# A change to a kernel

A Trainium2 kernel in raw Bass. Each change is traced through the code before it is run; then its result is given, and at the end why.

## The inputs

From the reference program:

~~~python
kernel_name = 'mk_flamingo_gated_d2_seqx_r8_ba0e2f'
~~~

The reference program's inputs, by name, type and shape:

~~~text
x: float32 [8, 56, 128]
ctx_1024: float32 [8, 1500, 128]
g_xattn: float32 [2]
g_ffn: float32 [2]
L0_ffn_w_q: float32 [128, 1024]
L0_ffn_keys: float32 [8, 32, 2, 64]
L0_ffn_w_down: float32 [8192, 128]
L0_ffn_w_up: float32 [8192, 128]
L1_xattn_Wq: float32 [128, 128]
L1_xattn_bq: float32 [128]
L1_xattn_Wk: float32 [128, 128]
L1_xattn_bk: float32 [128]
L1_xattn_Wv: float32 [128, 128]
L1_xattn_bv: float32 [128]
L1_xattn_Wo: float32 [128, 128]
L1_xattn_bo: float32 [128]
L1_ffn_W_router: float32 [128, 8]
L1_ffn_b_router: float32 [8]
L1_ffn_W1: float32 [8, 128, 512]
L1_ffn_b1: float32 [8, 512]
L1_ffn_W2: float32 [8, 512, 128]
L1_ffn_b2: float32 [8, 128]
~~~

## The kernel

This version passes the check below. Parts that the changes do not touch are left out, as marked.

~~~python
from contextlib import ExitStack
import concourse.bass as bass
from concourse import mybir
ALU = mybir.AluOpType
ACT = mybir.ActivationFunctionType
AX_X = mybir.AxisListType.X
F32 = mybir.dt.float32
BF16 = mybir.dt.bfloat16
I32 = mybir.dt.int32
U32 = mybir.dt.uint32
P = 128
BIG = 1.0e20
EPS = 1.0e-5
def view(ap, dims, offset=0):
    return bass.AP(tensor=ap.tensor, offset=ap.offset + offset, ap=[list(ap.ap[0])] + dims)
def build_gated_layers(nc, x, ctx_in, g_xattn, g_ffn, w_q, keys, w_tab, Wq, bq, Wk, bk, Wv, bv, Wo, bo,
                       W_router, b_router, W1, b1, W2, b2, out, stage=9):
    NB, NJ, D = x.shape
    NI = ctx_in.shape[1]
    TOK = NB * NJ
    LB = P // NB
    C = 100
    NS = NI // C
    assert NS * C == NI and NS < LB and D == P
    BS = LB * (NJ + NS - 2)
    STEPS = NJ + NS - 1
    PADJ = NS - 1
    JW = NJ + PADJ
    SLOT = C + 1
    PIECE = 500
    NPIECE = NI // PIECE
    SPP = PIECE // C
    TB = 5
    NTB = STEPS // TB
    assert NTB * TB == STEPS
    RING = 4
    DT_STEPS = PIECE // C
    JQ = NS * D + 3 * NS * NJ
    NHK, NK = keys.shape[0], keys.shape[1]
    FOLD = w_q.shape[1]
    NH = 16
    DH = D // NH
    HQ = NH * NJ
    NCH = -(-NI // P)
    VT, VTW = NH // 2, 2 * DH + 1
    VW = VT * VTW
    UNITS = NH // 2 * NPIECE
    PRODUCTS = ((0, 0), (0, 1), (0, 2), (1, 0), (1, 1), (2, 0))
    NPR = len(PRODUCTS) * 2 * DH
    KPIECE = 375
    KPB = NI // KPIECE
    NKP = NB * KPB
    EARLY = 12
    assert KPIECE * KPB == NI and 2 * (NKP - EARLY) <= NJ - 1
    BESIDE = [3] * 8 + [2] * (NCH * NB)
    assert 3 * 8 == UNITS and 2 * NCH == UNITS
    MAXROW_AT = 10
    NE, F = W1.shape[0], W1.shape[2]
    FC = F // P
    TT = TOK // 4
    with ExitStack() as ctx:
        def sb(name, shape, dt=F32):
            return ctx.enter_context(nc.sbuf_tensor(name, shape, dt))
        def sem(name):
            return ctx.enter_context(nc.semaphore(name))
        banks = ctx.enter_context(nc.psum_tensor("banks", [P, 8, 512], F32))
        ps = [banks[:, i, :] for i in range(8)]
        ctxT = sb("ctxT", [P, NB * NI])
        N_DIST, N_NAT, N_JUMP, N_R = NB * BS + P, RING * NS * D, NJ * C, (STEPS + 1) * SLOT
        arena = sb("arena", [P, N_DIST + N_NAT + N_JUMP + N_R])
        o_nat, o_jump, o_R = N_DIST, N_DIST + N_NAT, N_DIST + N_NAT + N_JUMP
        dist = arena[0:C, 0:N_DIST]
        nat = arena[0:C, o_nat:o_jump].rearrange("c (r s d) -> c r s d", r=RING, s=NS)
        jump = arena[:, o_jump:o_R]
        R = arena[:, o_R:]
        N_B = TB * C
        work = sb("work", [P, 10 * N_B + TB * SLOT])
        mring = work[:, 0:2 * N_B]
        dts = work[:, 2 * N_B:4 * N_B]
        wk = [[work[:, (4 + 3 * a + i) * N_B:(5 + 3 * a + i) * N_B] for i in range(3)] for a in range(2)]
        gate = work[:, 10 * N_B:]
        taken = 0
        def later(rows, n, dt=F32):
            nonlocal taken
            words = n if dt == F32 else -(-n // 2)
            ap = work[0:rows, taken:taken + words]
            taken += words
            assert taken <= 10 * N_B + TB * SLOT
            return ap if dt == F32 else ap.bitcast(dt)
# ... lines 90 to 101 left out
        key_parts = nc.dram_tensor("key_parts", (NB, 3, P, NI), BF16, kind="Internal").ap()
        query_parts = nc.dram_tensor("query_parts", (3, P, 2 * TOK), BF16, kind="Internal").ap()
        meanw = sb("meanw", [P, P])
        ones = sb("ones", [P, P])
        blk = sb("blk", [P, P])
        first = sb("first", [P, NB])
# ... lines 108 to 110 left out
        lmask = sb("lmask", [P, 4])
        twice = sb("twice", [P, C * 2])
        rowc2 = sb("rowc2", [C, NS])
        acc = sb("acc", [P, NJ])
        e_last = sb("e_last", [P, 1])
        hops = sb("hops", [P, 2, STEPS + 1])
        shf = sb("shf", [P, STEPS + 1])
        zt = mring[:, 0:NB * (NJ + 1)].rearrange("p (b j) -> p b j", b=NB)
        EB = work[0:C, 7 * N_B:7 * N_B + NB * (NJ + 1)].rearrange("c (b j) -> c b j", b=NB)
        Pm = R[0:C, 0:2 * NS * 2 * NJ].rearrange("c (r s n) -> c r s n", r=2, s=NS)
        U = work[:, 8 * N_B:8 * N_B + NB // 2 * D].rearrange("p (t d) -> p t d", d=D)
        o_am = 8 * N_B + NB // 2 * D
        A_RING = 6
        Am = work[0:C, o_am:o_am + A_RING * 2 * NJ].rearrange("c (a n) -> c a n", a=A_RING)
# ... lines 125 to 138 left out
        wqT = R[:, o_fold + 2 * FOLD:o_fold + 3 * FOLD]
        keyT = sb("keyT", [P, FOLD // 2])
        fold = sb("fold", [P, FOLD // 2])
# ... lines 142 to 153 left out
        KPW = NH // 2 * NI // 2
        kp_words = [ctxT[:, 0:KPW], ctxT[:, KPW:2 * KPW], arena[:, 0:KPW]]
        KP = [w.bitcast(BF16).rearrange("p (m i) -> p m i", m=NH // 2) for w in kp_words]
        assert KPW <= N_DIST
        QP = arena[:, o_att + 2 * HQ:o_att + 6 * HQ].bitcast(BF16).rearrange(
            "p (m b n) -> p m b n", m=NH // 2, b=NB)
        Qm = Pt.rearrange("p r n -> p (r n)")[:, 0:2 * TOK]
# ... lines 161 to 165 left out
        QS = later(P, 3 * 2 * TOK, BF16).rearrange("p (x n) -> p x n", x=3)
# ... lines 167 to 173 left out
        OAB = QS.rearrange("p x n -> p (x n)").bitcast(F32)[:, 0:2 * TOK].rearrange("p (a n) -> p a n", a=2)
# ... lines 175 to 199 left out
        s_nat2 = [sem(f"nat_again{b}") for b in range(NB)]
        s_pool = sem("pool_done")
        s_const = sem("constants_done")
        s_dve = sem("dve_done")
        s_act = sem("act_done")
        s_xT = sem("xT_transposed")
        s_xTe = sem("xT_copied")
# ... lines 207 to 227 left out
        s_where = sem("where_to_ready")
        s_jump = sem("jumps_ready")
        s_carry = sem("carries_ready")
        s_desk = sem("last_columns_deskewed")
        s_desk2 = sem("first_columns_deskewed")
        s_hit = sem("hit_ready")
        s_hop = sem("hop_ready")
        s_z = sem("hops_placed")
        s_eb = sem("hops_spread")
        s_ebc = sem("hops_spread_copied")
# ... lines 238 to 249 left out
        s_ks = sem("keys_split")
        s_kd = [sem(f"key_parts_stored{r}") for r in range(4)]
        s_kpl = [sem(f"key_parts_loaded{r}") for r in range(3)]
        s_am = sem("path_starts_ready_by_gpsimd")
        s_amv = sem("path_starts_ready_by_dve")
        s_pm = sem("path_masks_ready")
        s_qs = sem("queries_split")
        s_qd = sem("query_parts_stored")
        s_qp = sem("query_parts_laid")
        s_one = sem("ones_rows_ready")
        s_keyz = sem("key_tiles_zeroed")
        s_keys = sem("keys_loaded")
        s_foldT = sem("fold_inputs_transposed")
        s_foldc = sem("fold_inputs_copied")
        s_fold = sem("keys_folded")
        s_fold_sb = sem("folded_keys_copied")
# ... lines 266 to 310 left out
        s_fc = sem("output_copied")
        R_slot = lambda k, n, lo, cnt: view(R[:, :], [[SLOT, n], [1, cnt]], k * SLOT + lo)
        block = ctx.enter_context(nc.Block())
        @block.sync
        def _(sp):
            sp.dma_start(x_tok[:, :, :], x.rearrange("b j d -> (b j) d").rearrange("(t p) d -> p t d", t=4)
                         ).then_inc(s_x, 16)
# ... lines 318 to 326 left out
            for b in range(RING):
                sp.wait_ge(s_ct, NPIECE * (b + RING + 1))
                sp.wait_ge(s_sq, b + RING + 1)
                sp.dma_start(nat[:, b, :, :], ctx_in[b].rearrange("(s c) d -> c s d", c=C)
                             ).then_inc(s_nat2[b], 16)
            sp.wait_ge(s_dt, NTB * TB // DT_STEPS)
            for b in range(RING, NB):
                o = (b - RING) * NS * D
                sp.dma_start(dist[:, o:o + NS * D].rearrange("c (s d) -> c s d", d=D),
                             ctx_in[b].rearrange("(s c) d -> c s d", c=C)).then_inc(s_nat2[b], 16)
            sp.wait_ge(s_carry, 1)
            for lo, hi, s_d in ((NJ // 2, NJ, s_desk), (0, NJ // 2, s_desk2)):
                for s in range(LB):
                    sp.dma_start(view(jump[s:P - LB + s + 1:LB, :], [[1, (hi - lo) * C]], lo * C).rearrange(
                                     "p (j c) -> p j c", c=C),
                                 view(R[s:P - LB + s + 1:LB, :], [[SLOT, hi - lo], [1, C]], (lo + s) * SLOT + 1)
                                 ).then_inc(s_d, 16)
            sp.wait_ge(s_keyz, 1)
            sp.dma_start(wq_sb[:, :], w_q[:, :]).then_inc(s_keys, 16)
            kv = keys.rearrange("(m a) k p f -> a p k m f", a=2)
# ... lines 347 to 354 left out
            for g in range(VT):
                q, half = 32 * (g % 4), g // 4
                sp.dma_start(WoAB[q:q + r, half, :], Wo[G * g:G * g + r, :]).then_inc(s_w, 16)
                sp.dma_start(bvAB[q:q + r, half:half + 1], bv[G * g:G * g + r].rearrange("(d a) -> d a", a=1)
                             ).then_inc(s_w, 16)
            sp.dma_start(Wr[:, :], W_router[:, :]).then_inc(s_w, 16)
            sp.dma_start(brB[:, :], bass.AP(tensor=b_router.tensor, offset=0, ap=[[0, TT], [1, NE]])
                         ).then_inc(s_w, 16)
            sp.dma_start(b2s[:, :], b2.rearrange("e d -> d e"), allow_slow_non_contiguous=True).then_inc(s_w, 16)
            sp.dma_start(b1s[:, :], b1.rearrange("e (c p) -> p (e c)", p=P), allow_slow_non_contiguous=True
                         ).then_inc(s_w, 16)
            def load_key_parts(b):
                for c, (kx, _) in enumerate(PRODUCTS):
                    sp.dma_start(KP[b % 3][2 * DH * c:2 * DH * (c + 1), :, :],
                                 key_parts[b, kx].rearrange("(m r) i -> r m i", r=2 * DH)
                                 ).then_inc(s_kpl[b % 3], 16)
            for r in range(4):
                sp.wait_ge(s_kd[r], 16 * NKP // 4)
            sp.wait_ge(s_vc, NCH // 4 * NB)
            for b in range(2):
                load_key_parts(b)
            sp.wait_ge(s_qs, 1)
            sp.dma_start(query_parts.rearrange("x p n -> p x n"), QS).then_inc(s_qd, 16)
            sp.wait_ge(s_qd, 16)
            for c, (_, qx) in enumerate(PRODUCTS):
                sp.dma_start(QP[2 * DH * c:2 * DH * (c + 1), :, :, :].rearrange("r m b n -> r m (b n)"),
                             query_parts[qx].rearrange("(m r) n -> r m n", r=2 * DH)).then_inc(s_qp, 16)
            sp.wait_ge(s_otok, 4)
            load_key_parts(2)
# ... lines 384 to 394 left out
        def _(pool):
            n = 0
            def done(ins):
                nonlocal n
                n += 1
                ins.then_inc(s_pool, 1)
# ... lines 401 to 431 left out
            def where_to(k):
                pool.wait_ge(s_sgn, k + 1)
                nc.gpsimd.tensor_tensor(three(wk[k % 2][2][:, :]), view(twice1[:, :], [[0, TB], [1, C]]),
                                        three(wk[k % 2][0][:, :]), ALU.add).then_inc(s_where, 1)
            for k in range(NTB):
                if k >= 1:
                    where_to(k - 1)
                pool.wait_ge(s_scan, TB * (k + 1))
                if k >= 2:
                    pool.wait_ge(s_jump, k - 1)
# ... lines 442 to 444 left out
                nc.gpsimd.tensor_tensor(
                    three(wk[k % 2][1][:, :]), R_slot(t + 1, TB, 0, C),
                    three(mring[:, (k % 2) * TB * C:(k % 2 + 1) * TB * C]), ALU.subtract).then_inc(s_jin, 1)
            where_to(NTB - 1)
            for n in range(NKP + 1):
                if n == EARLY + 4:
                    pool.wait_ge(s_desk, 16 * LB)
                    pool.wait_ge(s_desk2, 16 * LB)
                    nc.gpsimd.memset(keyn, 0.0).then_inc(s_keyz, 1)
                if n < NKP:
                    pool.wait_ge(s_kev, n + 1)
# ... lines 456 to 462 left out
            s_t = s_tabs
            done2 = lambda ins: ins.then_inc(s_t, 1)
            pool.wait_ge(s_lane32, 1)
            done2(nc.gpsimd.tensor_scalar(mk[:, 0:1], l32[:, :], float(DH), None, ALU.is_lt))
            done2(nc.gpsimd.tensor_scalar(mk2[:, :], l32[:, :], float(2 * DH), None, ALU.is_lt))
            pool.wait_ge(s_t, 2)
            done2(nc.gpsimd.tensor_tensor(mk[:, 1:2], mk2[:, :], mk[:, 0:1], ALU.subtract))
            done2(nc.gpsimd.tensor_scalar(mku[:, :], mk2[:, :], -1.0, 1.0, ALU.mult, ALU.add))
            done2(nc.gpsimd.memset(bvAB[:, :], 0.0))
            pool.wait_ge(s_ebc, 1)
            for i in range(NB // 2 * NS):
                g, s = i // NS, i % NS
                if i % 2 == 0:
                    continue
                if i >= A_RING:
                    pool.wait_ge(s_pm, i - A_RING + 1)
                nc.gpsimd.tensor_scalar(
                    Am[:, i % A_RING, :].rearrange("c (b j) -> c b j", j=NJ), EB[:, 2 * g:2 * g + 2, 0:NJ],
                    rowc2[:, s:s + 1], None, ALU.is_le).then_inc(s_am, 1)
            pool.wait_ge(s_uT, 1)
            for r in range(4):
                pool.wait_ge(s_kd[r], 16 * NKP // 4)
            nc.gpsimd.iota(kiota, [[0, 2 * NHK], [1, NK]], base=-NK, channel_multiplier=0,
                           allow_small_or_imprecise_dtypes=True)
# ... lines 487 to 524 left out
        def _(act):
# ... lines 526 to 536 left out
            def dist_of(b):
                act.wait_ge(s_d2, b + 1)
                nc.scalar.activation(view(dist[:, :], [[JW, NS], [1, NJ]], b * BS + PADJ),
                                     dtmp[:, :].rearrange("c (s j) -> c s j", j=NJ), ACT.Sqrt
                                     ).then_inc(s_dist, 1)
# ... lines 542 to 554 left out
            def lane_distances(q):
                act.wait_ge(s_dt, q + 1)
                if q >= 2:
                    act.wait_ge(s_scan, DT_STEPS * (q - 1))
                nc.scalar.activation(dts[:, (q % 2) * PIECE:(q % 2 + 1) * PIECE], ps[q % 2][:, 0:PIECE],
                                     ACT.Copy).then_inc(s_dtc, 1)
            lane_distances(0)
            lane_distances(1)
            for k in range(NTB):
# ... lines 564 to 566 left out
                act.wait_ge(s_jin, 2 * k + 1)
                nc.scalar.activation(h[:, :], h[:, :], ACT.Sign, scale=-1.0).then_inc(s_act, 1)
                act.wait_ge(s_act, 2 * k + 1)
                nc.scalar.activation(h[:, :], h[:, :], ACT.Relu).then_inc(s_sgn, 1)
                act.wait_ge(s_jin, 2 * k + 2)
                nc.scalar.activation(g[:, :], g[:, :], ACT.Copy, scale=1.0e14, bias=1.0).then_inc(s_act, 1)
            act.wait_ge(s_jump, NTB)
            act.wait_ge(s_wk, 16 * 4)
            for n in range(NKP + 2):
                if n < NKP:
                    act.wait_ge(s_kp, n + 1)
                    if n >= 3:
# ... lines 579 to 585 left out
                if 1 <= n <= NKP:
                    m = n - 1
                    act.wait_ge(s_kr, n)
                    nc.scalar.activation(kq[:, m % 4, 1, :], kf[:, m % 3, :], ACT.Copy).then_inc(s_k2, 1)
                if n >= 2:
                    m = n - 2
                    act.wait_ge(s_ks, n - 1)
                    i = m % KPB * KPIECE
                    act.dma_start(key_parts[m // KPB, :, :, i:i + KPIECE].rearrange("x p i -> p x i"),
                                  kq[:, m % 4, :, :]).then_inc(s_kd[m % 4], 16)
            act.wait_ge(s_foldT, 1)
            nc.scalar.activation(wqT[:, 0:FOLD // 2], ps[1], ACT.Copy)
            nc.scalar.activation(wqT[:, FOLD // 2:], ps[2], ACT.Copy)
            nc.scalar.activation(keyT[:, :], ps[7], ACT.Copy).then_inc(s_foldc, 1)
            for half in range(2):
                act.wait_ge(s_ex, 2 * half + 2)
                for par in range(2):
                    nc.scalar.activation(U[64 * par:64 * par + NJ, 2 * half:2 * half + 2, :],
                                         ps[6 + half][64 * par:64 * par + NJ, 0:2 * D].rearrange(
                                             "p (t d) -> p t d", d=D), ACT.Copy).then_inc(s_u, 1)
                if half == 0:
                    act.wait_ge(s_fold, 1)
                    nc.scalar.activation(fold[:, :], ps[1], ACT.Copy).then_inc(s_fold_sb, 1)
            def deviation(k):
                act.wait_ge(s_var, k + 1)
                nc.scalar.activation(rstd[:, :], ps[0][:, 0:TOK], ACT.Sqrt, bias=epsc[:, 0:1]).then_inc(s_std, 1)
            deviation(1)
            act.wait_ge(s_xnk, 1)
# ... lines 614 to 635 left out
                def maxima_rows(b):
                    act.wait_ge(s_nmt, b + 1)
                    nc.scalar.activation(QP[NPR:NPR + 3, :, b, :], maxrows[b % 2], ACT.Copy).then_inc(s_nmc, 1)
                def head_sums(b):
                    act.wait_ge(s_pv, NCH * (b + 1))
                    if b >= 1:
                        act.wait_ge(s_ob, b)
                    nc.scalar.activation(Osb.rearrange("p a m q -> p (a m q)"), ps[6 + b % 2][:, 0:4 * NJ], ACT.Copy
                                         ).then_inc(s_oc, 1)
# ... lines 645 to 663 left out
                def hidden(i):
                    act.wait_ge(s_h, i + 1)
                    if i >= 4:
                        act.wait_ge(s_yu, i - 3)
                    nc.scalar.activation(hT[:, i % 4, :], ps[5 + i % 2][:, 0:TOK], ACT.Relu, bias=b1s[:, i:i + 1]
                                         ).then_inc(s_hc, 1)
# ... lines 670 to 691 left out
        def _(ve):
            n = 0
            def link(ins):
                nonlocal n
                n += 1
                ins.then_inc(s_dve, 1)
                ve.wait_ge(s_dve, n)
            nc.vector.memset(meanw[:, :], 1.0 / D)
            nc.vector.memset(ones[:, :], 1.0)
            nc.vector.memset(epsc[:, :], EPS)
            nc.vector.memset(e_last[:, :], 2.0 * (NI - 1))
            nc.vector.memset(view(dist[:, :], [[BS, NB], [JW, NS], [1, PADJ]]), BIG)
            nc.vector.memset(view(dist[:, :], [[BS, NB], [1, BS - NS * JW]], NS * JW), BIG)
            nc.vector.memset(dist[:, NB * BS:NB * BS + P], BIG)
            link(nc.vector.memset(gate[:, :], 1.0))
            nc.vector.memset(pad0[:, :], 0.0).then_inc(s_const, 1)
            ve.wait_ge(s_pool, 6)
            link(nc.vector.tensor_scalar(lane_i[:, :], pidx[:, :], LB - 1, None, ALU.bitwise_and))
            link(nc.vector.tensor_copy(lane[:, :], lane_i[:, :]))
            link(nc.vector.tensor_scalar(lane_i[:, :], pidx[:, :], 31, None, ALU.bitwise_and))
            nc.vector.tensor_copy(l32[:, :], lane_i[:, :]).then_inc(s_lane32, 1)
            ve.wait_ge(s_lane32, 1)
# ... lines 714 to 726 left out
            ve.wait_ge(s_dve, n)
            nc.vector.tensor_scalar(twice1[:, :], view(twice[:, :], [[2, C]]), -1.0, None, ALU.add
                                    ).then_inc(s_const, 1)
            def layernorm(k):
                ve.wait_ge(s_mean, k + 1)
                link(nc.vector.tensor_tensor(xc[:, :], xT[:, :], ps[0][:, 0:TOK], ALU.subtract))
                nc.vector.tensor_tensor(xsq[:, :], xc[:, :], xc[:, :], ALU.mult).then_inc(s_cen, 1)
                ve.wait_ge(s_std, k + 1)
                link(nc.vector.reciprocal(rstd[:, :], rstd[:, :]))
                nc.vector.tensor_tensor(xnT[:, :], xc[:, :], rstd[:, :], ALU.mult).then_inc(s_xn, 1)
                ve.wait_ge(s_xn, k + 1)
# ... lines 738 to 742 left out
            def d2_of(b):
                ve.wait_ge(s_dot, b + 1)
                ve.wait_ge(s_ab, b + 1)
                if b >= 1:
                    ve.wait_ge(s_dist, b)
                for part, (lo, hi) in enumerate(((0, 8), (8, NS))):
                    bank = ps[4 + 2 * (b % 2) + part]
                    last = nc.vector.tensor_tensor(dtmp[:, lo * NJ:hi * NJ], bank[0:C, 0:(hi - lo) * NJ],
                                                   absum[:, b % 2, lo * NJ:hi * NJ], ALU.add)
                link(last)
                nc.vector.tensor_scalar(dtmp[:, :], dtmp[:, :], 0.0, None, ALU.max).then_inc(s_d2, 1)
# ... lines 754 to 763 left out
            def memory_layer():
# ... lines 765 to 784 left out
                def down(t):
                    ve.wait_ge(s_gath[t], 16 * NHK)
                    link(nc.vector.tensor_tensor(pr, gath[:, t, :, 0:D], x_tok[:, t, :].unsqueeze(1).broadcast_to(
                        [TT, NHK, D]), ALU.mult))
                    nc.vector.tensor_reduce(hcol[:, t, :], pr, AX_X, ALU.add).then_inc(s_hcol, 1)
                    ve.wait_ge(s_hcol, t + 1)
                def up(t):
                    ve.wait_ge(s_gelu, t + 1)
                    link(nc.vector.tensor_tensor(hcol[:, t, :], hcol[:, t, :], score[:, t, :], ALU.mult))
                    link(nc.vector.tensor_tensor(pr, gath[:, t, :, D:], hcol[:, t, :].unsqueeze(2).broadcast_to(
                        [TT, NHK, D]), ALU.mult))
                    nc.vector.tensor_reduce(x_tok[:, t, :], view(prod[0:TT, :], [[1, D], [D, NHK]]), AX_X, ALU.add
                                            ).then_inc(s_otok, 1)
                    ve.wait_ge(s_otok, t + 1)
# ... lines 799 to 804 left out
                nc.vector.scalar_tensor_tensor(out=xT[:, :], in0=ps[0][:, 0:TOK], scalar=gt[:, 2:3],
                                               in1=xT[:, :], op0=ALU.mult, op1=ALU.add).then_inc(s_xr, 1)
                ve.wait_ge(s_xr, 2)
            def attention_layer():
# ... lines 809 to 811 left out
                q1 = ps[1][:, 0:TOK].rearrange("p (b q) -> p b q", q=NJ)
                nc.vector.tensor_scalar(q4[:, :, 0, :], q1, cols[:, 0:1], hm[:, 0:1], ALU.add, ALU.mult)
                link(nc.vector.tensor_scalar(q4[:, :, 1, :], q1, cols[:, 0:1], hm[:, 1:2], ALU.add, ALU.mult))
                link(nc.vector.tensor_copy(QS[:, 0, :], Qm))
                link(nc.vector.tensor_tensor(Qm, Qm, QS[:, 0, :], ALU.subtract))
                link(nc.vector.tensor_copy(QS[:, 1, :], Qm))
                nc.vector.tensor_tensor(QS[:, 2, :], Qm, QS[:, 1, :], ALU.subtract).then_inc(s_qs, 1)
                def reduce_scores(b, u):
                    k = b * UNITS + u
                    ve.wait_ge(s_s1, k + 1)
                    nc.vector.tensor_reduce(mx3[:, b % 2, u // NPIECE, u % NPIECE:u % NPIECE + 1],
                                            ps[k % (6 if b == 0 else 2)][0:2 * NJ, 0:PIECE], AX_X, ALU.max
                                            ).then_inc(s_mx, 1)
# ... lines 825 to 863 left out
                def chained(ins):
                    nonlocal n
                    n += 1
                    ins.then_inc(s_dve, 1)
# ... lines 868 to 934 left out
            def jumps(k):
                t = k * TB
                h, g, w = wk[k % 2]
                ve.wait_ge(s_act, 2 * k + 2)
                link(nc.vector.tensor_tensor(g[:, :], g[:, :], h[:, :], ALU.is_gt))
                ve.wait_ge(s_where, k + 1)
                nc.vector.tensor_tensor(R_slot(t, TB, 1, C), g[:, :].rearrange("p (t c) -> p t c", c=C),
                                        w[:, :].rearrange("p (t c) -> p t c", c=C), ALU.mult).then_inc(s_jump, 1)
# ... lines 943 to 976 left out
                                         shf[:, 0:STEPS - 1].unsqueeze(2), lmask[:, 0:1], None, ALU.mult))
            for k in range(NTB):
                v = R[:, k * TB * SLOT:(k + 1) * TB * SLOT]
                last = nc.vector.tensor_tensor_scan(v, gate[:, :], v, 0.0, ALU.mult, ALU.max)
            last.then_inc(s_carry, 1)
            nc.vector.memset(zt, 0.0)
            nc.vector.memset(U, 0.0)
            ve.wait_ge(s_desk, 16 * LB)
            for j in range(NJ - 1, 0, -1):
                if j < NJ - 1:
                    ve.wait_ge(s_hop, NJ - 1 - j)
                if j == NJ // 2 - 1:
                    ve.wait_ge(s_desk2, 16 * LB)
                e = e_last[:, 0:1] if j == NJ - 1 else ps[4][:, j + 1:j + 2]
                nc.vector.scalar_tensor_tensor(
                    out=mring[:, 6 * C:8 * C].rearrange("p (c k) -> p c k", k=2),
                    in0=twice[:, :].rearrange("p (c k) -> p c k", k=2), scalar=e,
                    in1=view(jump[:, :], [[1, C], [0, 2]], j * C),
                    op0=ALU.is_equal, op1=ALU.mult, accum_out=acc[:, j:j + 1]).then_inc(s_hit, 1)
            ve.wait_ge(s_hop, NJ - 1)
            nc.vector.tensor_tensor(zt[:, :, 1:NJ], ps[4][:, 1:NJ].unsqueeze(1).broadcast_to([P, NB, NJ - 1]),
                                    first[:, :].unsqueeze(2).broadcast_to([P, NB, NJ - 1]), ALU.mult)
            nc.vector.tensor_scalar(zt[:, :, NJ:NJ + 1], first[:, :].unsqueeze(2), 2.0 * (NI - 1), None, ALU.mult
                                    ).then_inc(s_z, 1)
            ve.wait_ge(s_eb, 1)
            nc.vector.tensor_copy(EB[:, :, :], ps[5][0:C, 0:NB * (NJ + 1)].rearrange(
                "c (b j) -> c b j", b=NB)).then_inc(s_ebc, 1)
            ve.wait_ge(s_ebc, 1)
            def path_starts(i):
                g, s = i // NS, i % NS
                if i >= A_RING:
                    ve.wait_ge(s_pm, i - A_RING + 1)
                nc.vector.tensor_scalar(
                    Am[:, i % A_RING, :].rearrange("c (b j) -> c b j", j=NJ), EB[:, 2 * g:2 * g + 2, 0:NJ],
                    rowc2[:, s:s + 1], None, ALU.is_le).then_inc(s_amv, 1)
            path_starts(0)
            for i in range(NB // 2 * NS):
                g, s = i // NS, i % NS
                if i % 2 == 0 and i + 2 < NB // 2 * NS:
                    path_starts(i + 2)
                if s == 0 and g >= 2:
                    ve.wait_ge(s_ex, g - 1)
                if i % 2:
                    ve.wait_ge(s_am, i // 2 + 1)
                else:
                    ve.wait_ge(s_amv, i // 2 + 1)
                nc.vector.scalar_tensor_tensor(
                    out=Pm[:, g % 2, s, :].rearrange("c (b j) -> c b j", j=NJ),
                    in0=EB[:, 2 * g:2 * g + 2, 1:NJ + 1], scalar=rowc2[:, s:s + 1],
                    in1=Am[:, i % A_RING, :].rearrange("c (b j) -> c b j", j=NJ), op0=ALU.is_ge, op1=ALU.mult
                    ).then_inc(s_pm, 1)
            ve.wait_ge(s_uT, 1)
            ve.wait_ge(s_gate, 1)
# ... lines 1030 to 1049 left out
        def _(pe):
# ... lines 1051 to 1056 left out
            def layernorm_sums(k):
                nc.tensor.matmul(ps[0][:, 0:TOK], meanw[:, :], xT[:, :], start=True, stop=True
                                 ).then_inc(s_mean, 1)
                pe.wait_ge(s_cen, k + 1 + (k > 0))
                nc.tensor.matmul(ps[0][:, 0:TOK], meanw[:, :], xsq[:, :], start=True, stop=True
                                 ).then_inc(s_var, 1)
# ... lines 1063 to 1066 left out
            def dots(b):
                pe.wait_ge(s_ctA, (NPIECE - 1) * (b + 1))
                pe.wait_ge(s_ctV, b + 1)
                if b >= 2:
                    pe.wait_ge(s_d2, b - 1)
                for s in range(NS):
                    bank, o = (ps[4 + 2 * (b % 2)], s) if s < 8 else (ps[5 + 2 * (b % 2)], s - 8)
                    last = nc.tensor.matmul(bank[0:C, o * NJ:(o + 1) * NJ],
                                            ctxT[:, b * NI + s * C:b * NI + (s + 1) * C],
                                            xm2[:, b * NJ:(b + 1) * NJ], start=True, stop=True)
                last.then_inc(s_dot, 1)
# ... lines 1078 to 1102 left out
            pe.wait_ge(s_wk, 16 * 4)
            def keys_of(n, part):
                if n >= 3 and part == 0:
                    pe.wait_ge(s_kev, n - 2)
                lo, hi = (0, KPIECE // 2) if part == 0 else (KPIECE // 2, KPIECE)
                ins = nc.tensor.matmul(ps[1 + n % 3][:, lo:hi], Wk_sb[:, :],
                                       ctxT[:, n * KPIECE + lo:n * KPIECE + hi], start=True, stop=True)
                if part == 1:
                    ins.then_inc(s_kp, 1)
            pe.wait_ge(s_dtc, NTB)
            for n in range(EARLY):
                keys_of(n, 0)
                keys_of(n, 1)
            for j in range(NJ - 1, 0, -1):
                pe.wait_ge(s_hit, NJ - j)
                nc.tensor.matmul(ps[4][:, j:j + 1], blk[:, :], acc[:, j:j + 1], start=True, stop=True
                                 ).then_inc(s_hop, 1)
                i = NJ - 1 - j
                if i < 2 * (NKP - EARLY):
                    keys_of(EARLY + i // 2, i % 2)
            pe.wait_ge(s_z, 1)
            nc.tensor.matmul(ps[5][0:C, 0:NB * (NJ + 1)], ones[:, 0:C],
                             zt[:, :, :].rearrange("p b j -> p (b j)"), start=True, stop=True).then_inc(s_eb, 1)
            pe.wait_ge(s_keys, 16 * 5)
            pe.wait_ge(s_kev, NKP)
            for c in range(8):
                nc.tensor.transpose(ps[1 + c // 4][:, (c % 4) * P:(c % 4 + 1) * P], wq_sb[:, c * P:(c + 1) * P],
                                    ident[:, :])
            for c in range(8):
                last = nc.tensor.transpose(ps[7][:, c * 2 * NK:(c + 1) * 2 * NK], keyn[:, c, :],
                                           ident[0:2 * NK, 0:2 * NK])
            last.then_inc(s_foldT, 1)
            for g in range(NB // 2):
                pe.wait_ge(s_pm, NS * (g + 1))
# ... lines 1137 to 1208 left out
                def maxima_to_rows(b):
                    pe.wait_ge(s_np, b + 1)
                    if b >= 2:
                        pe.wait_ge(s_ob, b - 1)
                    for pair in range(NH // 2):
                        last = nc.tensor.transpose(maxrows[b % 2][:, pair, :], npart[:, pair, :],
                                                   identb[0:2 * NJ, 0:2 * NJ])
                    last.then_inc(s_nmt, 1)
# ... lines 1217 to 1278 left out
                def hidden(i):
                    e, c = i // FC, i % FC
                    if i >= 2:
                        pe.wait_ge(s_hc, i - 1)
                    nc.tensor.matmul(ps[5 + i % 2][:, 0:TOK], W1s[:, e, c * P:(c + 1) * P], xnT[:, :],
                                     start=True, stop=True).then_inc(s_h, 1)
                def output(i):
                    e, c = i // FC, i % FC
                    pe.wait_ge(s_hc, i + 1)
                    if c == 0 and e >= 2:
                        pe.wait_ge(s_yc, e - 1)
                    nc.tensor.matmul(ps[7 if e % 2 else 0][:, 0:TOK], W2s[:, i, :], hT[:, i % 4, :],
                                         start=(c == 0), stop=(c == FC - 1)).then_inc(s_yu, 1)
# ... lines 1292 to 1317 left out
_INS = ["x", "ctx_1024", "g_xattn", "g_ffn", "L0_ffn_w_q", "L0_ffn_keys", "w_tab",
# ... lines 1319 to 1321 left out
def kernel(**inputs):
# ... lines 1323 to 1329 left out
    for name in _INS:
        a = np.ascontiguousarray(laid[name])
        arrays[f"in_{name}"] = a
        args.append(nc.dram_tensor(f"in_{name}", a.shape, mybir.dt.from_np(a.dtype), kind="ExternalInput").ap())
    shape = np.asarray(inputs["x"]).shape
    args.append(nc.dram_tensor("out_x", shape, mybir.dt.float32, kind="ExternalOutput").ap())
# ... lines 1336 to 1339 left out
~~~

## The check

Each version is built for the chip and then run in the instruction-level simulator with its race detector on. The run must end, and the outputs must be finite and agree with the reference within bounds. A version can fail by a data race, a semaphore race, a deadlock, NaN or inf, wrong values, a read of memory that it has not written, or a refusal by the build. The simulator fills memory that was never written with NaN and refuses most reads of bytes that still belong to an earlier tile.

## Change 1, to the kernel above

~~~diff
--- before.py
+++ after.py
@@ -6,6 +6,7 @@
 AX_X = mybir.AxisListType.X
 F32 = mybir.dt.float32
 BF16 = mybir.dt.bfloat16
+F16 = mybir.dt.float16
 I32 = mybir.dt.int32
 U32 = mybir.dt.uint32
 P = 128
@@ -23,6 +24,8 @@
     NS = NI // C
     assert NS * C == NI and NS < LB and D == P
     BS = LB * (NJ + NS - 2)
+    assert NI <= 2048
+    OFF = float(NI)
     STEPS = NJ + NS - 1
     PADJ = NS - 1
     JW = NJ + PADJ
@@ -72,6 +75,9 @@
         dist = arena[0:C, 0:N_DIST]
         nat = arena[0:C, o_nat:o_jump].rearrange("c (r s d) -> c r s d", r=RING, s=NS)
         jump = arena[:, o_jump:o_R]
+        jslot = arena[:, o_jump:o_jump + STEPS * C // 2].bitcast(F16)
+        o_jcol = o_jump + STEPS * C // 2
+        jcol = arena[:, o_jcol:o_jcol + NJ * C // 2].bitcast(F16)
         R = arena[:, o_R:]
         N_B = TB * C
         work = sb("work", [P, 10 * N_B + TB * SLOT])
@@ -111,7 +117,9 @@
         lmask = sb("lmask", [P, 4])
         twice = sb("twice", [P, C * 2])
         rowc2 = sb("rowc2", [C, NS])
-        acc = sb("acc", [P, NJ])
+        rowc21 = sb("rowc21", [C, NS])
+        acc = sb("acc", [P, NJ], F16)
+        blk16 = sb("blk16", [P, P], F16)
         e_last = sb("e_last", [P, 1])
         hops = sb("hops", [P, 2, STEPS + 1])
         shf = sb("shf", [P, STEPS + 1])
@@ -200,6 +208,7 @@
         s_nat2 = [sem(f"nat_again{b}") for b in range(NB)]
         s_pool = sem("pool_done")
         s_const = sem("constants_done")
+        s_blk = sem("lanes_of_a_batch_in_float16")
         s_dve = sem("dve_done")
         s_act = sem("act_done")
         s_xT = sem("xT_transposed")
@@ -228,8 +237,8 @@
         s_where = sem("where_to_ready")
         s_jump = sem("jumps_ready")
         s_carry = sem("carries_ready")
-        s_desk = sem("last_columns_deskewed")
-        s_desk2 = sem("first_columns_deskewed")
+        s_j16 = sem("jumps_in_float16")
+        s_desk = sem("jumps_deskewed")
         s_hit = sem("hit_ready")
         s_hop = sem("hop_ready")
         s_z = sem("hops_placed")
@@ -250,11 +259,10 @@
         s_ks = sem("keys_split")
         s_kd = [sem(f"key_parts_stored{r}") for r in range(4)]
         s_kpl = [sem(f"key_parts_loaded{r}") for r in range(3)]
-        s_am = sem("path_starts_ready_by_gpsimd")
-        s_amv = sem("path_starts_ready_by_dve")
+        s_am = sem("path_starts_ready")
         s_pm = sem("path_masks_ready")
         s_qs = sem("queries_split")
-        s_qd = sem("query_parts_stored")
+        s_qd = [sem(f"query_part_stored{x}") for x in range(3)]
         s_qp = sem("query_parts_laid")
         s_one = sem("ones_rows_ready")
         s_keyz = sem("key_tiles_zeroed")
@@ -311,6 +319,9 @@
         s_fc = sem("output_copied")
         R_slot = lambda k, n, lo, cnt: view(R[:, :], [[SLOT, n], [1, cnt]], k * SLOT + lo)
         block = ctx.enter_context(nc.Block())
+        def deskew(queue, s):
+            lanes, slot = slice(s, P - LB + s + 1, LB), min(s, NS - 1)
+            queue.dma_start(jcol[lanes, :], jslot[lanes, slot * C:(slot + NJ) * C]).then_inc(s_desk, 16)
         @block.sync
         def _(sp):
             sp.dma_start(x_tok[:, :, :], x.rearrange("b j d -> (b j) d").rearrange("(t p) d -> p t d", t=4)
@@ -334,13 +345,9 @@
                 o = (b - RING) * NS * D
                 sp.dma_start(dist[:, o:o + NS * D].rearrange("c (s d) -> c s d", d=D),
                              ctx_in[b].rearrange("(s c) d -> c s d", c=C)).then_inc(s_nat2[b], 16)
-            sp.wait_ge(s_carry, 1)
-            for lo, hi, s_d in ((NJ // 2, NJ, s_desk), (0, NJ // 2, s_desk2)):
-                for s in range(LB):
-                    sp.dma_start(view(jump[s:P - LB + s + 1:LB, :], [[1, (hi - lo) * C]], lo * C).rearrange(
-                                     "p (j c) -> p j c", c=C),
-                                 view(R[s:P - LB + s + 1:LB, :], [[SLOT, hi - lo], [1, C]], (lo + s) * SLOT + 1)
-                                 ).then_inc(s_d, 16)
+            sp.wait_ge(s_j16, NTB)
+            for s in range(0, LB, 2):
+                deskew(sp, s)
             sp.wait_ge(s_keyz, 1)
             sp.dma_start(wq_sb[:, :], w_q[:, :]).then_inc(s_keys, 16)
             kv = keys.rearrange("(m a) k p f -> a p k m f", a=2)
@@ -373,10 +380,11 @@
             sp.wait_ge(s_vc, NCH // 4 * NB)
             for b in range(2):
                 load_key_parts(b)
-            sp.wait_ge(s_qs, 1)
-            sp.dma_start(query_parts.rearrange("x p n -> p x n"), QS).then_inc(s_qd, 16)
-            sp.wait_ge(s_qd, 16)
-            for c, (_, qx) in enumerate(PRODUCTS):
+            for part in range(3):
+                sp.wait_ge(s_qs, part + 1)
+                sp.dma_start(query_parts[part], QS[:, part, :]).then_inc(s_qd[part], 16)
+            for c, (_, qx) in sorted(enumerate(PRODUCTS), key=lambda product: product[1][1]):
+                sp.wait_ge(s_qd[qx], 16)
                 sp.dma_start(QP[2 * DH * c:2 * DH * (c + 1), :, :, :].rearrange("r m b n -> r m (b n)"),
                              query_parts[qx].rearrange("(m r) n -> r m n", r=2 * DH)).then_inc(s_qp, 16)
             sp.wait_ge(s_otok, 4)
@@ -449,7 +457,6 @@
             for n in range(NKP + 1):
                 if n == EARLY + 4:
                     pool.wait_ge(s_desk, 16 * LB)
-                    pool.wait_ge(s_desk2, 16 * LB)
                     nc.gpsimd.memset(keyn, 0.0).then_inc(s_keyz, 1)
                 if n < NKP:
                     pool.wait_ge(s_kev, n + 1)
@@ -469,16 +476,6 @@
             done2(nc.gpsimd.tensor_tensor(mk[:, 1:2], mk2[:, :], mk[:, 0:1], ALU.subtract))
             done2(nc.gpsimd.tensor_scalar(mku[:, :], mk2[:, :], -1.0, 1.0, ALU.mult, ALU.add))
             done2(nc.gpsimd.memset(bvAB[:, :], 0.0))
-            pool.wait_ge(s_ebc, 1)
-            for i in range(NB // 2 * NS):
-                g, s = i // NS, i % NS
-                if i % 2 == 0:
-                    continue
-                if i >= A_RING:
-                    pool.wait_ge(s_pm, i - A_RING + 1)
-                nc.gpsimd.tensor_scalar(
-                    Am[:, i % A_RING, :].rearrange("c (b j) -> c b j", j=NJ), EB[:, 2 * g:2 * g + 2, 0:NJ],
-                    rowc2[:, s:s + 1], None, ALU.is_le).then_inc(s_am, 1)
             pool.wait_ge(s_uT, 1)
             for r in range(4):
                 pool.wait_ge(s_kd[r], 16 * NKP // 4)
@@ -572,7 +569,7 @@
                 nc.scalar.activation(g[:, :], g[:, :], ACT.Copy, scale=1.0e14, bias=1.0).then_inc(s_act, 1)
             act.wait_ge(s_jump, NTB)
             act.wait_ge(s_wk, 16 * 4)
-            for n in range(NKP + 2):
+            def key_step(n):
                 if n < NKP:
                     act.wait_ge(s_kp, n + 1)
                     if n >= 3:
@@ -593,19 +590,44 @@
                     i = m % KPB * KPIECE
                     act.dma_start(key_parts[m // KPB, :, :, i:i + KPIECE].rearrange("x p i -> p x i"),
                                   kq[:, m % 4, :, :]).then_inc(s_kd[m % 4], 16)
-            act.wait_ge(s_foldT, 1)
-            nc.scalar.activation(wqT[:, 0:FOLD // 2], ps[1], ACT.Copy)
-            nc.scalar.activation(wqT[:, FOLD // 2:], ps[2], ACT.Copy)
-            nc.scalar.activation(keyT[:, :], ps[7], ACT.Copy).then_inc(s_foldc, 1)
-            for half in range(2):
+            BEFORE = 5
+            for i in range(BEFORE):
+                key_step(i)
+            for k in range(NTB):
+                act.wait_ge(s_carry, k + 1)
+                nc.scalar.activation(jslot[:, k * TB * C:(k + 1) * TB * C].rearrange("p (t c) -> p t c", c=C),
+                                     R_slot(k * TB, TB, 1, C), ACT.Copy, bias=-OFF).then_inc(s_j16, 1)
+            act.wait_ge(s_j16, NTB)
+            for s in range(1, LB, 2):
+                deskew(act, s)
+            for i in range(BEFORE, NKP + 2):
+                key_step(i)
+            def path_starts(g):
+                for s in range(NS):
+                    i = g * NS + s
+                    if i >= A_RING:
+                        act.wait_ge(s_pm, i - A_RING + 1)
+                    nc.scalar.activation(Am[:, i % A_RING, :].rearrange("c (b j) -> c b j", j=NJ),
+                                         EB[:, 2 * g:2 * g + 2, 0:NJ], ACT.Relu, scale=-1.0,
+                                         bias=rowc21[:, s:s + 1]).then_inc(s_am, 1)
+            def path_sums(half):
                 act.wait_ge(s_ex, 2 * half + 2)
                 for par in range(2):
                     nc.scalar.activation(U[64 * par:64 * par + NJ, 2 * half:2 * half + 2, :],
                                          ps[6 + half][64 * par:64 * par + NJ, 0:2 * D].rearrange(
                                              "p (t d) -> p t d", d=D), ACT.Copy).then_inc(s_u, 1)
-                if half == 0:
-                    act.wait_ge(s_fold, 1)
-                    nc.scalar.activation(fold[:, :], ps[1], ACT.Copy).then_inc(s_fold_sb, 1)
+            act.wait_ge(s_ebc, 1)
+            path_starts(0)
+            act.wait_ge(s_foldT, 1)
+            nc.scalar.activation(wqT[:, 0:FOLD // 2], ps[1], ACT.Copy)
+            nc.scalar.activation(wqT[:, FOLD // 2:], ps[2], ACT.Copy)
+            nc.scalar.activation(keyT[:, :], ps[7], ACT.Copy).then_inc(s_foldc, 1)
+            for g in range(1, NB // 2):
+                path_starts(g)
+            path_sums(0)
+            act.wait_ge(s_fold, 1)
+            nc.scalar.activation(fold[:, :], ps[1], ACT.Copy).then_inc(s_fold_sb, 1)
+            path_sums(1)
             def deviation(k):
                 act.wait_ge(s_var, k + 1)
                 nc.scalar.activation(rstd[:, :], ps[0][:, 0:TOK], ACT.Sqrt, bias=epsc[:, 0:1]).then_inc(s_std, 1)
@@ -699,7 +721,7 @@
             nc.vector.memset(meanw[:, :], 1.0 / D)
             nc.vector.memset(ones[:, :], 1.0)
             nc.vector.memset(epsc[:, :], EPS)
-            nc.vector.memset(e_last[:, :], 2.0 * (NI - 1))
+            nc.vector.memset(e_last[:, :], 2.0 * (NI - 1) - OFF)
             nc.vector.memset(view(dist[:, :], [[BS, NB], [JW, NS], [1, PADJ]]), BIG)
             nc.vector.memset(view(dist[:, :], [[BS, NB], [1, BS - NS * JW]], NS * JW), BIG)
             nc.vector.memset(dist[:, NB * BS:NB * BS + P], BIG)
@@ -707,6 +729,7 @@
             nc.vector.memset(pad0[:, :], 0.0).then_inc(s_const, 1)
             ve.wait_ge(s_pool, 6)
             link(nc.vector.tensor_scalar(lane_i[:, :], pidx[:, :], LB - 1, None, ALU.bitwise_and))
+            nc.vector.tensor_scalar(rowc21[:, :], rowc2[:, :], 1.0, None, ALU.add)
             link(nc.vector.tensor_copy(lane[:, :], lane_i[:, :]))
             link(nc.vector.tensor_scalar(lane_i[:, :], pidx[:, :], 31, None, ALU.bitwise_and))
             nc.vector.tensor_copy(l32[:, :], lane_i[:, :]).then_inc(s_lane32, 1)
@@ -727,6 +750,9 @@
             ve.wait_ge(s_dve, n)
             nc.vector.tensor_scalar(twice1[:, :], view(twice[:, :], [[2, C]]), -1.0, None, ALU.add
                                     ).then_inc(s_const, 1)
+            ve.wait_ge(s_const, 3)
+            nc.vector.tensor_scalar(twice[:, :], twice[:, :], -OFF, None, ALU.add)
+            nc.vector.tensor_copy(blk16[:, :], blk[:, :]).then_inc(s_blk, 1)
             def layernorm(k):
                 ve.wait_ge(s_mean, k + 1)
                 link(nc.vector.tensor_tensor(xc[:, :], xT[:, :], ps[0][:, 0:TOK], ALU.subtract))
@@ -812,9 +838,11 @@
                 q1 = ps[1][:, 0:TOK].rearrange("p (b q) -> p b q", q=NJ)
                 nc.vector.tensor_scalar(q4[:, :, 0, :], q1, cols[:, 0:1], hm[:, 0:1], ALU.add, ALU.mult)
                 link(nc.vector.tensor_scalar(q4[:, :, 1, :], q1, cols[:, 0:1], hm[:, 1:2], ALU.add, ALU.mult))
-                link(nc.vector.tensor_copy(QS[:, 0, :], Qm))
+                nc.vector.tensor_copy(QS[:, 0, :], Qm).then_inc(s_qs, 1)
+                ve.wait_ge(s_qs, 1)
                 link(nc.vector.tensor_tensor(Qm, Qm, QS[:, 0, :], ALU.subtract))
-                link(nc.vector.tensor_copy(QS[:, 1, :], Qm))
+                nc.vector.tensor_copy(QS[:, 1, :], Qm).then_inc(s_qs, 1)
+                ve.wait_ge(s_qs, 2)
                 nc.vector.tensor_tensor(QS[:, 2, :], Qm, QS[:, 1, :], ALU.subtract).then_inc(s_qs, 1)
                 def reduce_scores(b, u):
                     k = b * UNITS + u
@@ -977,53 +1005,38 @@
                                          shf[:, 0:STEPS - 1].unsqueeze(2), lmask[:, 0:1], None, ALU.mult))
             for k in range(NTB):
                 v = R[:, k * TB * SLOT:(k + 1) * TB * SLOT]
-                last = nc.vector.tensor_tensor_scan(v, gate[:, :], v, 0.0, ALU.mult, ALU.max)
-            last.then_inc(s_carry, 1)
+                nc.vector.tensor_tensor_scan(v, gate[:, :], v, 0.0, ALU.mult, ALU.max).then_inc(s_carry, 1)
             nc.vector.memset(zt, 0.0)
             nc.vector.memset(U, 0.0)
             ve.wait_ge(s_desk, 16 * LB)
             for j in range(NJ - 1, 0, -1):
                 if j < NJ - 1:
                     ve.wait_ge(s_hop, NJ - 1 - j)
-                if j == NJ // 2 - 1:
-                    ve.wait_ge(s_desk2, 16 * LB)
                 e = e_last[:, 0:1] if j == NJ - 1 else ps[4][:, j + 1:j + 2]
                 nc.vector.scalar_tensor_tensor(
                     out=mring[:, 6 * C:8 * C].rearrange("p (c k) -> p c k", k=2),
                     in0=twice[:, :].rearrange("p (c k) -> p c k", k=2), scalar=e,
-                    in1=view(jump[:, :], [[1, C], [0, 2]], j * C),
+                    in1=view(jcol, [[1, C], [0, 2]], j * C),
                     op0=ALU.is_equal, op1=ALU.mult, accum_out=acc[:, j:j + 1]).then_inc(s_hit, 1)
             ve.wait_ge(s_hop, NJ - 1)
-            nc.vector.tensor_tensor(zt[:, :, 1:NJ], ps[4][:, 1:NJ].unsqueeze(1).broadcast_to([P, NB, NJ - 1]),
-                                    first[:, :].unsqueeze(2).broadcast_to([P, NB, NJ - 1]), ALU.mult)
+            nc.vector.scalar_tensor_tensor(
+                out=zt[:, :, 1:NJ], in0=ps[4][:, 1:NJ].unsqueeze(1).broadcast_to([P, NB, NJ - 1]), scalar=OFF,
+                in1=first[:, :].unsqueeze(2).broadcast_to([P, NB, NJ - 1]), op0=ALU.add, op1=ALU.mult)
             nc.vector.tensor_scalar(zt[:, :, NJ:NJ + 1], first[:, :].unsqueeze(2), 2.0 * (NI - 1), None, ALU.mult
                                     ).then_inc(s_z, 1)
             ve.wait_ge(s_eb, 1)
             nc.vector.tensor_copy(EB[:, :, :], ps[5][0:C, 0:NB * (NJ + 1)].rearrange(
                 "c (b j) -> c b j", b=NB)).then_inc(s_ebc, 1)
             ve.wait_ge(s_ebc, 1)
-            def path_starts(i):
-                g, s = i // NS, i % NS
-                if i >= A_RING:
-                    ve.wait_ge(s_pm, i - A_RING + 1)
-                nc.vector.tensor_scalar(
-                    Am[:, i % A_RING, :].rearrange("c (b j) -> c b j", j=NJ), EB[:, 2 * g:2 * g + 2, 0:NJ],
-                    rowc2[:, s:s + 1], None, ALU.is_le).then_inc(s_amv, 1)
-            path_starts(0)
             for i in range(NB // 2 * NS):
                 g, s = i // NS, i % NS
-                if i % 2 == 0 and i + 2 < NB // 2 * NS:
-                    path_starts(i + 2)
                 if s == 0 and g >= 2:
                     ve.wait_ge(s_ex, g - 1)
-                if i % 2:
-                    ve.wait_ge(s_am, i // 2 + 1)
-                else:
-                    ve.wait_ge(s_amv, i // 2 + 1)
+                ve.wait_ge(s_am, i + 1)
                 nc.vector.scalar_tensor_tensor(
                     out=Pm[:, g % 2, s, :].rearrange("c (b j) -> c b j", j=NJ),
                     in0=EB[:, 2 * g:2 * g + 2, 1:NJ + 1], scalar=rowc2[:, s:s + 1],
-                    in1=Am[:, i % A_RING, :].rearrange("c (b j) -> c b j", j=NJ), op0=ALU.is_ge, op1=ALU.mult
+                    in1=Am[:, i % A_RING, :].rearrange("c (b j) -> c b j", j=NJ), op0=ALU.is_ge, op1=ALU.min
                     ).then_inc(s_pm, 1)
             ve.wait_ge(s_uT, 1)
             ve.wait_ge(s_gate, 1)
@@ -1110,12 +1123,13 @@
                 if part == 1:
                     ins.then_inc(s_kp, 1)
             pe.wait_ge(s_dtc, NTB)
+            pe.wait_ge(s_blk, 1)
             for n in range(EARLY):
                 keys_of(n, 0)
                 keys_of(n, 1)
             for j in range(NJ - 1, 0, -1):
                 pe.wait_ge(s_hit, NJ - j)
-                nc.tensor.matmul(ps[4][:, j:j + 1], blk[:, :], acc[:, j:j + 1], start=True, stop=True
+                nc.tensor.matmul(ps[4][:, j:j + 1], blk16[:, :], acc[:, j:j + 1], start=True, stop=True
                                  ).then_inc(s_hop, 1)
                 i = NJ - 1 - j
                 if i < 2 * (NKP - EARLY):
~~~

### Trace

1. The diff, in order.
 - `F16`, `OFF = float(NI)` and an assert on NI.
 - `jslot` and `jcol`: float16 views of `arena` from `o_jump`.
 - `rowc21`, `blk16`; `acc` becomes float16. New `s_blk`, `s_j16`; `s_desk2` and `s_amv` go; `s_qd` becomes a list of three.
 - `deskew`: even s on SP, odd s on ACT.
 - Query parts are stored and loaded part by part.
 - Pool drops its `s_desk2` wait and its half of `Am`.
 - ACT: `key_step` split at 5, float16 copies of `R`, all of `Am`, reordered fold and sums.
 - DVE: shifted `twice` and `e_last`, `rowc21`, `blk16`, split `s_qs`, `s_carry` per scan, hop loop on `jcol`, `zt` adds OFF, `Pm` uses min.
 - PE: waits `s_blk`, multiplies by `blk16`.

2. Sizes. `BESIDE` asserts 3*8 == UNITS, and UNITS = 8*NPIECE, so NPIECE = 3, NI = 1500, NS = 15. KPB = 4; 2*NCH = 24 agrees with NCH = 12. NB = 8 follows if LB = 16 (NS < LB; NB = 8 also fits `RING` and the four groups). NJ >= 41, and NJ + 14 is a multiple of 5. NJ = 51 is used as a sample: STEPS = 65, NTB = 13.

3. Does `jcol` fit in the jump region? N_JUMP = NJ*C = 5100 words. `jslot` takes 65*50 = 3250 and `jcol` 51*50 = 2550, in total 5800. `jcol` therefore runs 700 words into `R`, for every NJ (7*C). This needs following.
 - Earlier contents of R[0:700]: scans write slots, and ACT copies `R_slot(k * TB, TB, 1, C)`. SP waits `s_j16 >= NTB`, and ACT waits the same before its DMAs. Thus all 13 scans and copies have completed before any byte of `jcol` is written.
 - Later contents: `Pm = R[0:C, 0:60*NJ]` is written by DVE after `s_ebc`, which follows the last `s_hop`, itself after the last `jcol` read.
 - `wqT` sits at `o_fold + 2*FOLD`. The definition of `o_fold` is left out. FOLD = 1024 follows from eight 128-wide transposes. In the old order `wqT` was written while `Pm` was live, so it must lie outside `Pm`: `o_fold + 2048 >= 60*NJ`, which gives 1012 or more for NJ = 51. The overlap ends at 700. Whether `wq_sb` and `keyn`, written after `s_desk` during the hops, start at `o_fold` is left out. No printed line places anything but `Pm` below 700.

4. `deskew` indices. Lane s needs R slot j + s. s = 0: `jslot` 0..5100; s = 7: slots 7..57; s = 14: slots 14..64, the last of 65. s = 15 is clipped to 14. Can lane 15 count? Its positions begin at 1500, so 2i >= 3000, while targets are at most 2998; `is_equal` gives 0, and its entry is a finite written value. Each slice has 8 partitions stepped in dim 0 and contiguous runs: legal.

5. `s_desk` takes increments from two queues. The Trainium skill's DMA page warns that two in-flight DMAs sharing a semaphore can meet an intermediate wait early. Both waits here are for `16 * LB` = 256, the sum of all sixteen, so no subset can satisfy them.

6. Is float16 exact? `R` holds integers: 0 or `twice1` plus 0 or 1, at most about 3199 even on lane 15. Minus 1500 gives -1500..1699, inside ±2048, where float16 holds every integer. A hit gives one nonzero product; `acc` is jump - 1500 or 0, and `blk16` sums lanes into fp32 PSUM. The next compare is against `twice - OFF`; the start is `2.0 * (NI - 1) - OFF`. `zt` adds OFF before multiplying by `first`, so the old value returns. The column NJ keeps 2*(NI-1). The encoding closes.

7. Operands. `scalar_tensor_tensor` has `twice` and `jcol` in SBUF starting at partition 0, with only the pointer scalar in PSUM. `zt` has one PSUM tensor input and an immediate. The matmul has both operands float16. `view(jcol, ...)` rebuilds an AP from `ap.tensor`; the dtype belongs to the tensor handle, so a bitcast handle must carry F16. Could `accum_out` of float16 be refused as low precision? The Trainium skill does not say; it stays an open risk.

8. Who writes the new constants? `blk16` is copied after `ve.wait_ge(s_const, 3)`, and PE waits `s_blk`. `twice` is shifted in place after `ve.wait_ge(s_const, 3)`. The third increment is counted from `pad0`, `twice1` and one in the left-out lines; if the count differs, the reach of that wait changes, and this is not visible. The shifted `twice` has no increment, but DVE later waits on its own later increments, and its queue is strict FIFO by the PSUM page, so those waits cover it before the hop loop. `rowc21` reads `rowc2` just after `s_pool >= 6`; the writer of `rowc2` is left out. ACT meets `rowc21` only after `s_ebc`, which is far later on DVE.

9. New `Am` and `Pm`. ACT computes relu(rowc2 + 1 - EB): at least 1 where EB <= rowc2, otherwise 0, all integers. `min` with `is_ge` in {0,1} gives the conjunction. The old product gives the same. Ring: i = 6 waits `s_pm` 1, so Pm 0 has read slot 0; i = 59 waits 54, so Pm 53 is done with slot 5. DVE waits `s_am` i + 1. Reads and reuse are ordered.

10. Deadlock by the ACT order?
 - `key_step(0..4)` needs `s_kp` up to 5, which PE supplies within EARLY, and Pool results for those keys, before Pool's stop at n = 16.
 - ACT then waits `s_carry`. PE stalls at key 8 (it needs `s_kev` 6), while the scans are issued by DVE without `s_kp` in the printed lines. PE work for the carries, if any, is in left-out lines before the key loop.
 - After the deskew, ACT goes on with `key_step(5)`; Pool at 16 is released by `s_desk`; DVE hops run and PE interleaves keys 12..31. `s_keyz` releases SP.
 - `path_starts(0)` goes to i = 14, needing `s_pm` 9: only group 0. Then `s_foldT`, which PE issues before its group loop. `path_starts(3)` needs `s_pm` 54, whose DVE side waits `s_ex` 2, the first two groups. `s_foldc` was already given. The copies `s_u` and `s_fold_sb` come later, but no wait up to `s_ex` 2 appears to need them in printed code; the old code gave `s_u` only after `s_ex` 2 too, and `s_fold_sb` as well. The chain advances.

11. Removed Pool block: its `s_ebc` and `s_pm` waits go too. Pool's next step waits `s_uT`, which follows all `Pm` work, and `s_kd`, so `kiota` stays ordered.

12. Query parts. DVE increments `s_qs` to 1, 2, 3 as each part completes, and waits 1 and 2 before subtracting. SP stores part x after `s_qs` x + 1, then loads only after `s_qd[qx] >= 16`. Sorted order is c = 0, 3, 5, 1, 4, 2, with destinations still indexed by c. `QS[:, 1, :]` is written while part 0 is being read: disjoint bytes. Six increments of `s_qp` remain. `OAB` reuse of `QS` is in left-out lines, but a full `s_qp` implies all stores finished.

13. Space: `blk16` adds 256 B and `rowc21` 60 B, with `acc` shrinking; semaphores grow by two net. Neither total can be formed here.

14. Weighing. No printed line yields a certain fault. The riskiest access is the `jcol` tail in R[0:700], closed by `sp.wait_ge(s_j16, NTB)` before and the `s_hop` chain before `Pm` after. The remaining doubts include the float16 `accum_out`, the hidden place of `wq_sb` and `keyn`, the third `s_const` increment and the writer of `rowc2`. The forecast is a pass.

Verdict before the run: it passes the check (chance of passing: 76 in 100).

### Result

The version passed the check.

## Why change 1 passed

A near version failed with a semaphore race:

~~~text
SemaphoreRace: SP (I-176) waits for semaphore $180 query_parts_stored >= 16, which can be met by SP (I-170) (incremented it to 16) and also by SP (I-174) (incremented it to 48): on hardware the wait may pass after either.
~~~

From that version to this one (the hunks that bear on the fault; 7 others are left out):

~~~diff
--- before.py
+++ after.py
@@ -264,5 +263,5 @@
         s_pm = sem("path_masks_ready")
         s_qs = sem("queries_split")
-        s_qd = sem("query_parts_stored")
+        s_qd = [sem(f"query_part_stored{x}") for x in range(3)]
         s_qp = sem("query_parts_laid")
         s_one = sem("ones_rows_ready")
@@ -384,7 +383,7 @@
             for part in range(3):
                 sp.wait_ge(s_qs, part + 1)
-                sp.dma_start(query_parts[part], QS[:, part, :]).then_inc(s_qd, 16)
+                sp.dma_start(query_parts[part], QS[:, part, :]).then_inc(s_qd[part], 16)
             for c, (_, qx) in sorted(enumerate(PRODUCTS), key=lambda product: product[1][1]):
-                sp.wait_ge(s_qd, 16 * (qx + 1))
+                sp.wait_ge(s_qd[qx], 16)
                 sp.dma_start(QP[2 * DH * c:2 * DH * (c + 1), :, :, :].rearrange("r m b n -> r m (b n)"),
                              query_parts[qx].rearrange("(m r) n -> r m n", r=2 * DH)).then_inc(s_qp, 16)
~~~

The split query store could most easily have broken. Three DMAs are issued as each part becomes ready: `sp.dma_start(query_parts[part], QS[:, part, :]).then_inc(s_qd[part], 16)`. Nothing between them waits for an earlier store to land. Each load then waits on its own part, `sp.wait_ge(s_qd[qx], 16)`, and each semaphore in that list receives exactly one increment of 16.

The near version gave all three stores one `s_qd` and waited for `16 * (qx + 1)`. The message names that wait: `query_parts_stored >= 16` can be met by SP (I-170), which took it to 16, and by SP (I-174), which took it to 48. I-170 and I-174 are likely the stores of part 0 and part 2.

The deciding rule is in the message, and the Trainium skill's DMA page gives the cause: a DMA's engines finish independently, so two DMAs in flight on one semaphore can fill each other's count. A load of part 0 could then read `query_parts[0]` in DRAM before it had landed.

The kernel before the change had one store of all of `QS` followed by one wait for 16, so its single semaphore had nothing to mix with. Another semaphore shared by several DMAs, `s_desk`, is safe because its waits ask for the total, `16 * LB`.

The trace in hindsight. The forecast was right. Step 12 decided it, by matching each load to `s_qd[qx] >= 16` on a per-part semaphore. Step 5 stated the hazard itself, but for `s_desk`; step 12 did not say that a single `s_qd` would have raced.



Steps 3, 8, 10 and 11 rested partly on left-out lines: the place of `wq_sb` and `keyn`, the third `s_const` increment and the writer of `rowc2`, the `s_kev` increments, and the increment of `s_uT`. The pass settles these doubts for the simulator, along with the float16 `accum_out` of step 7; the chip was not run.

To carry over. When one DMA is split into several that may be in flight together, check that every wait for part of them has its own semaphore, or that each increment it does not count is ordered after the wait or after the increments it counts; for a wait on the total of all of them a shared semaphore is sound.
